# A change to a kernel

A Trainium2 kernel in raw Bass. Each change is traced through the code before it is run; then its result is given, and at the end why.

## The inputs

From the reference program:

~~~python
kernel_name = 'mk_perceiver_d1_seqx_r2_522e7c'
~~~

The reference program's inputs, by name, type and shape:

~~~text
x: float32 [1, 256, 512]
ctx_1024: float32 [1, 25088, 512]
L0_xattn_Wq: float32 [512, 512]
L0_xattn_Wk: float32 [512, 512]
L0_xattn_Wv: float32 [512, 512]
L0_xattn_gq: float32 [32]
L0_xattn_bq: float32 [32]
L0_xattn_gk: float32 [32]
L0_xattn_bk: float32 [32]
L0_xattn_Wp: float32 [512, 512]
L0_xattn_bp: float32 [512]
L0_attn_qkv_w: float32 [512, 1536]
L0_attn_qkv_b: float32 [1536]
L0_attn_out_w: float32 [512, 512]
L0_attn_out_b: float32 [512]
L0_ffn_ln_g: float32 [512]
L0_ffn_ln_b: float32 [512]
L0_ffn_router_w: float32 [512, 8]
L0_ffn_up_W: float32 [8, 512, 2048]
L0_ffn_up_b: float32 [8, 2048]
L0_ffn_down_W: float32 [8, 2048, 512]
L0_ffn_down_b: float32 [8, 512]
L0_ffn_spec0_W: float32 [2, 2048, 2048]
L0_ffn_spec0_b: float32 [2, 2048]
L0_ffn_ln0_g: float32 [2, 2048]
L0_ffn_ln0_b: float32 [2, 2048]
L0_ffn_spec1a_W: float32 [2, 2048, 1024]
L0_ffn_spec1a_b: float32 [2, 1024]
L0_ffn_spec1b_W: float32 [2, 1024, 2048]
L0_ffn_spec1b_b: float32 [2, 2048]
L0_ffn_ln1_g: float32 [2, 2048]
L0_ffn_ln1_b: float32 [2, 2048]
L0_ffn_spec2_W: float32 [2, 2048, 2048]
L0_ffn_spec2_b: float32 [2, 2048]
~~~

## The kernel

This version passes the check below. Parts that the changes do not touch are left out, as marked.

~~~python
from contextlib import ExitStack
import concourse.bass as bass
from concourse import mybir
TOK, C, H, D = 256, 512, 16, 32
NK = 25088
P = 128
TT, CT = TOK // P, C // P
KT = NK // P
HG = P // D
NG = H // HG
F, E, HALVES = 2048, 8, 2
FT = F // P
# ... lines 13 to 30 left out
OUT_TILES = {"up0": 16, "up1": 16, "up2": 16, "up3": 16, "spec0": 16, "spec1a": 8, "spec1b": 16,
             "spec2": 16, "down0": 0, "down1": 0, "down2": 0, "down3": 0}
NORMS = ["spec0", "spec1b"]
NORM_OUT = {"spec0": "h1", "spec1b": "h2"}
STEPS = {
# ... lines 36 to 40 left out
NORM_AFTER = {layer: norm for (layer, _), (step, norm) in STEPS.items() if step == "apply"}
def layer_chunks(name, kt):
    return (E // HALVES) if name.startswith("down") else OUT_TILES[name] * kt * P // CHUNK
ROOT_STEPS = 4
ROOT_OPS = 3 + 3 * ROOT_STEPS
CHUNKS = {n: layer_chunks(n, kt) for n, _, kt, *_ in LAYERS}
CHUNKS_HALF = sum(CHUNKS.values())
# ... lines 48 to 55 stand in the diff
    EARLY_BASE[_n] = sum(EARLY[m] for m in EARLY_BASE)
# ... lines 57 to 66 stand in the diff
for _n, _per in (("up_b", 4 * FT), ("spec0_b", FT), ("ln0_g", FT), ("ln0_b", FT), ("spec1a_b", 8),
                 ("spec1b_b", FT), ("ln1_g", FT), ("ln1_b", FT), ("spec2_b", FT)):
    COLS[_n] = (BIAS_COLS, _per)
    BIAS_COLS += 2 * _per
# ... lines 71 to 73 left out
def perceiver_block(nc, a, out, NKT=KT):
    f32, f32r = mybir.dt.float32, mybir.dt.float32r
    ALU, ACT, AX = mybir.AluOpType, mybir.ActivationFunctionType, mybir.AxisListType.X
    nq = (NKT - 4) // UNROLL
    life = ExitStack()
    with life:
        def sb(name, shape, dt=f32, scope=life):
            return scope.enter_context(nc.sbuf_tensor(name, shape, dt))
        def ps(name, shape, scope):
            return scope.enter_context(nc.psum_tensor(name, shape, f32))
        def sem(name):
            return life.enter_context(nc.semaphore(name))
        named = {}
        def once(name):
            if name not in named:
                named[name] = sem(name)
            return named[name]
# ... lines 91 to 93 left out
        wv = sb("wv", [P, CT, C], f32, setup)
        centre = sb("centre", [P, P], f32, setup)
        head_vecs = sb("head_vecs", [P, 4, D], f32, setup)
        x_t = sb("x_t", [P, CT, TOK], f32, setup)
        big = [sb(f"setup_big{i}", [P, TT, C], f32, setup) for i in range(2)]
        q_parts = sb("q_parts", [P, TT, H, 4, D], f32, setup)
# ... lines 100 to 111 left out
        xn = sb("x_norm", [P, TT, C])
        ident = sb("ident", [P, P])
        neg_half = sb("neg_half", [P, 1])
        stat = sb("stat", [P, 4, 32])
# ... lines 116 to 121 left out
        rows = sb("bias_rows", [P, 5, C], f32, early)
# ... lines 123 to 128 left out
        wk_hi = sb("wk_hi", [P, CT, C], f32r, attn)
        wk_lo = sb("wk_lo", [P, CT, C], f32r, attn)
        wv_hi = sb("wv_hi", [P, CT, C], f32r, attn)
        wv_lo = sb("wv_lo", [P, CT, C], f32r, attn)
        q4 = sb("q4", [P, H, TOK], f32r, attn)
# ... lines 134 to 142 left out
        zeros = probs[-1][:, 0:2].rearrange("p h t -> p (h t)")
        ident_r = sb("ident_r", [P, P], f32r, attn)
        psum_a = ExitStack()
        o_ps = ps("o_ps", [P, NG, TOK], psum_a)
        kv_ps = ps("kv_ps", [P, 2, C], psum_a)
        s_ps = ps("s_ps", [P, HG, TOK], psum_a)
        t_ps = ps("t_ps", [P, 2, C], psum_a)
# ... lines 150 to 158 left out
        mid_t = sb("mid_t", [P, CT, TOK], f32, mid)
        causal = sb("causal", [P, TOK + P], f32, mid)
        masked = [sb(f"masked{i}", [P, TOK + P], f32, mid) for i in range(8)]
        norm = sb("lin_norm", [P, CT, TOK], f32, mid)
# ... lines 163 to 166 left out
        po = ps("po", [P, 4, 512], psum_m)
        psum_m.close()
        ffn = ExitStack()
        hid = {n: (sb(f"{n}_hi", [P, FT, TOK], f32r, ffn), sb(f"{n}_lo", [P, FT, TOK], f32r, ffn))
               for n in ("h1", "h2")}
        pre = sb("pre", [P, FT, TOK], f32, ffn)
        stage = [sb(f"stage{i}", [P, TOK], f32, ffn) for i in range(4)]
        sq = [sb(f"sq{i}", [P, 4, TOK], f32, ffn) for i in range(2)]
# ... lines 175 to 180 stand in the diff
        rt = sb("router_tmp", [P, 8, TT, E], f32, ffn)
        lower = sb("lower", [P, E, E], f32, ffn)
        psum_f = ExitStack()
        y_ps = ps("y_ps", [P, TT, C], psum_f)
        f_ps = ps("f_ps", [P, 4, 512], psum_f)
        m_ps = ps("m_ps", [P, 2, 512], psum_f)
        psum_f.close()
        ffn.close()
        def as_rows(t):
# ... lines 190 to 195 stand in the diff
        k_sq_made, k_sum_made = sem("k_sq_made"), sem("k_sum_made")
        k_kept = sem("k_kept")
        k_var_made, k_dev_made = sem("k_var_made"), sem("k_dev_made")
        k_normed, k_hi_made, k_split = sem("k_normed"), sem("k_hi_made"), sem("k_split")
        t_made = sem("t_made")
        kt_even_made, kt_odd_made = sem("kt_even_made"), sem("kt_odd_made")
        s_made, probs_made, av_made = sem("s_made"), sem("probs_made"), sem("av_made")
        v_copied = sem("v_copied")
        w_in = [sem(f"w_in{i}") for i in range(RAW)]
# ... lines 205 to 211 stand in the diff
        sq_made, sq_summed, var_made = sem("sq_made"), sem("sq_summed"), sem("var_made")
        root_step, scaled = sem("root_step"), sem("scaled")
        applied = sem("applied")
        done = sem("done")
        def wait(eng, s, v):
            if not isinstance(v, int) or v > 0:
                eng.wait_ge(s, v)
        def n_of(it, r, per=1, more=0):
# ... lines 220 to 224 left out
        def at(half, per_half, q, per_q, more):
            v = half * per_half + more
            return v if isinstance(q, int) and q == 0 else v + q * per_q
        def one(t, i):
            return t[:, i] if isinstance(i, int) else t[:, bass.ds(i, 1)].rearrange("p o t -> p (o t)")
        def per_row(ap2, n):
            return ap2.unsqueeze(2).to_broadcast([ap2.shape[0], ap2.shape[1], n])
        def repeat(ap2, n):
            return ap2.unsqueeze(1).to_broadcast([ap2.shape[0], n, ap2.shape[1]])
# ... lines 234 to 242 left out
        def _(sp):
            for name, dst in (("x", x), ("wq", wq), ("wk", wk), ("wv", wv), ("head_vecs", head_vecs)):
                sp.dma_start(dst[:], a[name]).then_inc(once(name + "_in"), 16)
            def load_ctx(it, r):
                wait(sp, ctx_lo_made, n_of(it, r, 1, -3))
# ... lines 248 to 255 left out
            for name, dst in (("bias_rows", rows), ("out_w", out_w), ("ln_rows", lnv),
                              ("router_w", router_w), ("down_b", down_b), ("bias_cols", vec)):
                sp.dma_start(dst[:], a[name]).then_inc(once(name + "_in"), 16)
            sp.wait_ge(once("q4_made"), NG)
            for name, dst in (("wp", wp), ("qkv_w", qkv_w)):
                sp.dma_start(dst[:], a[name]).then_inc(once(name + "_in"), 16)
# ... lines 262 to 269 left out
            for i in range(4):
                sp.wait_ge(w_lo_made, HALVES * CHUNKS_HALF + (i - RAW + 1))
                sp.sem_inc(w_in[i % RAW], 16)
# ... lines 273 to 276 left out
        def _(pool):
            g = nc.gpsimd
            own, count = sem("pool_own"), [0]
            def link(ins):
                count[0] += 1
                ins.then_inc(own, 1)
                pool.wait_ge(own, count[0])
            def deviations(n, tag):
                pool.wait_ge(once(tag + "_var"), 1)
                g.tensor_tensor(stat[:, 2, 0:n], stat[:, 3, 0:n], neg_half[:].to_broadcast([P, n]),
                                ALU.pow).then_inc(once(tag + "_dev"), 1)
# ... lines 288 to 296 left out
            link(g.affine_select(out=c3, in_=c3, compare_op=ALU.is_ge, fill=0.0, base=D - 1,
                                 pattern=[[D, HG], [0, D]], channel_multiplier=-1))
            g.tensor_tensor(centre[:], centre[:], ident[:], ALU.add).then_inc(once("consts"), 1)
            for i in range(2):
                link(g.memset(k_hl[i][:].bitcast(f32), 0.0))
# ... lines 302 to 311 stand in the diff
                g.tensor_tensor(ctx_lo[r % 2][:], raw[r % 4][:], ctx_hi[r % 2][:].bitcast(f32),
                                ALU.subtract).then_inc(ctx_lo_made, 1)
            def deviation(it, r):
                pool.wait_ge(k_sum_made, n_of(it, r, 1, 1))
                g.tensor_tensor(k_var[:, 1], k_var[:, 0], k_eps[:].to_broadcast([P, H]), ALU.add)\
                    .then_inc(k_var_made, 1)
                pool.wait_ge(k_var_made, n_of(it, r, 1, 1))
                wait(pool, k_normed, n_of(it, r))
                g.tensor_tensor(k_var[:, 2], k_var[:, 1], neg_half[:].to_broadcast([P, H]), ALU.pow)\
                    .then_inc(k_dev_made, 1)
            def step(it, r, last=False):
                if not last:
# ... lines 324 to 336 stand in the diff
                link(g.affine_select(out=causal[:, first:first + n], in_=causal[:, first:first + n],
                                     compare_op=ALU.is_ge, fill=0.0, base=0, pattern=[[1, n]],
                                     channel_multiplier=-1))
            g.memset(ones[:], 1.0).then_inc(once("mid_consts"), 1)
            deviations(TT, "x1")
            pool.wait_ge(once("x1n_made"), TT)
            g.tensor_tensor(x[:], x[:], repeat(rows[:, 1], TT), ALU.add).then_inc(once("x1_offset"), 1)
# ... lines 344 to 351 left out
            pool.sem_inc(h_made, 4)
            def low_tiles(half, dst, base):
                def make(q):
                    for i in range(4):
                        pool.wait_ge(h_hi_made, at(half, TILES_HALF, q, 4, base + i + 1))
# ... lines 357 to 360 left out
            with pool.Fori(0, HALVES) as half:
                for name, kind, kt, src, dst, e, last in LAYERS:
# ... lines 363 to 366 left out
                    if name in NORM_AFTER:
                        norm = NORM_AFTER[name]
# ... lines 369 to 372 left out
        def _(act):
            s = nc.scalar
            def sigmoid(it, r, grp):
                act.wait_ge(s_made, n_of(it, r, NG, grp + 1))
                act.wait_ge(av_made, n_of(it, r, NG, grp + 1))
                s.activation(probs[grp][:], s_ps[:], ACT.Sigmoid).then_inc(probs_made, 1)
            def copy_turned(it, r, grp):
                act.wait_ge(t_made, n_of(it, r, NG, grp + 1))
                wait(act, s_made, n_of(it, r, NG, grp - 3))
# ... lines 382 to 384 left out
            def square(it, r):
                act.wait_ge(k_made, n_of(it, r, 1, 1))
                wait(act, k_sum_made, n_of(it, r))
# ... lines 388 to 392 left out
            def step(it, r, keys=True):
                if not (is_first(it, r, 0) or is_first(it, r, 1)):
                    sigmoid(it, r - 2, 2)
                    copy_turned(it, r - 2, 3)
                    sigmoid(it, r - 2, 3)
                if not is_first(it, r, 0):
                    copy_turned(it, r - 1, 0)
                if keys:
                    square(it, r)
                if not is_first(it, r, 0):
                    sigmoid(it, r - 1, 0)
                    copy_turned(it, r - 1, 1)
                    sigmoid(it, r - 1, 1)
                    copy_turned(it, r - 1, 2)
# ... lines 407 to 419 left out
            def high(half, q, base, i):
# ... lines 421 to 434 left out
            def column(key, half, q, per_q, more):
                first, per = COLS[key]
                i = at(half, per, q, per_q, first + more)
                return vec[:, i:i + 1] if isinstance(i, int) else vec[:, bass.ds(i, 1)]
            with act.Fori(0, HALVES) as half:
                for name, kind, kt, src, dst, e, last in LAYERS:
                    per = OUT_TILES[name] // layer_chunks(name, kt)
                    for q in quads(act, name, kt):
                        for i in range(4):
                            for j in range(per):
# ... lines 445 to 453 left out
                                if kind == "gelu":
                                    act.wait_ge(h_made, at(half, TILES_HALF, q, 4 * per,
# ... lines 456 to 462 left out
                    step, norm = STEPS.get((name, "end"), (None, None))
                    if step == "squares":
                        k0 = NORMS.index(norm)
                        for k in range(4):
                            act.wait_ge(centred, half * 8 + (4 * k0 + k + 1))
                            if k >= 2:
                                act.wait_ge(sq_summed, half * 8 + (4 * k0 + k - 1))
                            s.activation(sq[k % 2][:], pre[:, 4 * k:4 * k + 4], ACT.Square)\
                                .then_inc(sq_made, 1)
                    if step == "apply":
                        k0 = NORMS.index(norm)
                        with act.Fori(0, 4) as q:
                            act.wait_ge(scaled, at(half, 8, q, 1, 4 * k0 + 1))
                            for i in range(4):
                                act.wait_ge(h_made, at(half, TILES_HALF, q, 4, STAGE_BASE[norm] + i + 1))
# ... lines 478 to 483 left out
        def _(dve):
            v = nc.vector
            own, count = sem("dve_own"), [0]
            def link(ins):
                count[0] += 1
                ins.then_inc(own, 1)
                dve.wait_ge(own, count[0])
                return ins
            def low(half, q, base, i):
                dve.wait_ge(w_hi_made, at(half, CHUNKS_HALF, q, 4, base + i + 1))
                v.tensor_tensor(w_lo[i][:], w_raw[i % RAW][:], w_hi[i][:].bitcast(f32), ALU.subtract)\
                    .then_inc(w_lo_made, 1)
            def row_stats(src, tag):
# ... lines 497 to 499 left out
                v.tensor_scalar(stat[:, 3, 0:TT], row_mean[:, :, 1], 1e-5, None, ALU.add)\
                    .then_inc(once(tag + "_var"), 1)
                dve.wait_ge(once(tag + "_dev"), 1)
            def layernorm_rows(dst, src, tag):
                row_stats(src, tag)
# ... lines 505 to 561 stand in the diff
                else:
                    dve.wait_ge(raw_in[r % 4], it * 16 + 16 * (r // 4 + 1))
                wait(dve, v_made, n_of(it, r, 1, -1))
                v.tensor_copy(ctx_hi[r % 2][:], raw[r % 4][:]).then_inc(ctx_hi_made, 1)
            def copy_turned(it, r, grp):
                dve.wait_ge(t_made, n_of(it, r, NG, grp + 1))
                wait(dve, s_made, n_of(it, r, NG, grp - 3))
# ... lines 569 to 571 left out
            def copy_values(it, r):
                dve.wait_ge(v_made, n_of(it, r, 1, 1))
                wait(dve, av_made, n_of(it, r, NG))
                v.tensor_copy(v_sb[r % 2][:], kv_ps[:, 1]).then_inc(v_copied, 1)
            def sum_squares(it, r):
                dve.wait_ge(k_sq_made, n_of(it, r, 1, 1))
                v.tensor_reduce(k_var[:, 0], k_sq[:], AX, ALU.add).then_inc(k_sum_made, 1)
# ... lines 579 to 583 left out
            def split_keys(it, r):
                dve.wait_ge(k_normed, n_of(it, r, 1, 1))
                hi, lo = (k_hl[r % 2][:, :, i, 0:D - 1] for i in range(2))
                wait(dve, t_made, n_of(it, r, NG, -NG))
                v.tensor_copy(hi, k_n[:]).then_inc(k_hi_made, 1)
                dve.wait_ge(k_hi_made, n_of(it, r, 1, 1))
                v.tensor_tensor(lo, k_n[:], hi.bitcast(f32), ALU.subtract).then_inc(k_split, 1)
            def step(it, r, keys=True, more=True):
                if not is_first(it, r, 0):
                    normalise(it, r - 1)
                    split_keys(it, r - 1)
                if not (is_first(it, r, 0) or is_first(it, r, 1)):
                    copy_turned(it, r - 2, 3)
                if not is_first(it, r, 0):
                    copy_values(it, r - 1)
                if more:
                    high_part(it, r + 1)
                if not is_first(it, r, 0):
                    copy_turned(it, r - 1, 0)
                if keys:
                    sum_squares(it, r)
# ... lines 605 to 612 stand in the diff
                    step(it, r)
            step(nq, 2)
            step(nq, 3, more=False)
            step(nq, 4, keys=False, more=False)
            copy_turned(nq, 3, 3)
            dve.wait_ge(av_made, NG * (NKT + 1))
            v.tensor_copy(o_t[:, 0:2], o_ps[:, 0:2]).then_inc(once("attention_done"), 1)
            dve.wait_ge(once("x_offset"), 1)
# ... lines 621 to 624 left out
            for i in range(TT):
                dve.wait_ge(once("x1n_turned"), i + 1)
                v.tensor_copy(mid_t[:, :, i * P:(i + 1) * P],
                              po[:, i].rearrange("p (c t) -> p c t", c=CT)).then_inc(once("x1_t_made"), 1)
            low(0, 0, 0, 0)
            low(0, 0, 0, 1)
            for i in range(TT):
# ... lines 632 to 634 left out
                dve.sem_inc(once("qkv_copied"), 1)
# ... lines 636 to 641 left out
            for i in range(TT):
                dve.wait_ge(once("qk_turned"), i + 1)
                for k in range(2):
                    v.tensor_copy(qk_t[:, k, :, i * P:(i + 1) * P],
                                  po[:, 2 * i + k].rearrange("p (g t) -> p g t", g=NG))\
                        .then_inc(once("qk_t_made"), 1)
            dve.wait_ge(once("mid_consts"), 1)
            for h in range(H):
                dve.wait_ge(once("lin_scores"), h + 1)
# ... lines 651 to 663 stand in the diff
            dve.wait_ge(once("x1_offset"), 1)
            for i in range(TT):
                dve.wait_ge(once("self_made"), i + 1)
                v.tensor_tensor(x[:, i], x[:, i], pm[:, 2 + i], ALU.add).then_inc(once("x2_made"), 1)
# ... lines 668 to 672 left out
            for i in range(TT):
                link(v.scalar_tensor_tensor(nx[:, i], xn[:, i], row_mean[:, i, 0:1], lnv[:, 0],
                                            ALU.subtract, ALU.mult))
                v.scalar_tensor_tensor(nx[:, i], nx[:, i], stat[:, 2, i:i + 1], lnv[:, 1],
                                       ALU.mult, ALU.add).then_inc(once("nx_made"), 1)
            for i in range(TT):
                dve.wait_ge(once("nx_turned"), i + 1)
                v.tensor_copy(nx_t[:, :, i * P:(i + 1) * P],
                              f_ps[:, i].rearrange("p (c t) -> p c t", c=CT)).then_inc(once("nx_t_made"), 1)
            dve.wait_ge(once("nx_t_made"), TT)
            link(v.tensor_copy(hid["xn"][0][:], nx_t))
            v.tensor_tensor(hid["xn"][1][:], nx_t, hid["xn"][0][:].bitcast(f32), ALU.subtract)\
# ... lines 685 to 688 left out
            v.tensor_tensor(rt[:, 0], lg, per_row(rt[:, 2, :, 0], E), ALU.subtract)\
                .then_inc(once("logits_less_max"), 1)
            dve.wait_ge(once("router_exp"), 1)
            link(v.tensor_reduce(rt[:, 2, :, 0], rt[:, 1], AX, ALU.add))
# ... lines 693 to 698 stand in the diff
            link(v.tensor_tensor(cmp[0], others, mine, ALU.is_gt))
            link(v.tensor_tensor(cmp[1], others, mine, ALU.is_equal))
            link(v.tensor_tensor(cmp[1], cmp[1], lower[:].unsqueeze(1).to_broadcast(shape), ALU.mult))
            link(v.tensor_tensor(cmp[0], cmp[0], cmp[1], ALU.add))
            link(v.tensor_reduce(rt[:, 4], cmp[0], AX, ALU.add))
            link(v.tensor_scalar(rt[:, 4], rt[:, 4], 2.0, None, ALU.is_lt))
            link(v.tensor_tensor(rt[:, 5], rt[:, 4], rt[:, 3], ALU.mult))
            link(v.tensor_reduce(rt[:, 2, :, 0], rt[:, 5], AX, ALU.add))
            link(v.reciprocal(rt[:, 2, :, 1], rt[:, 2, :, 0]))
# ... lines 708 to 713 stand in the diff
                v.tensor_copy(gate[:, 4 * k:4 * k + 4],
# ... lines 715 to 731 stand in the diff
                readers = [l[0] for l in LAYERS if l[3] == dst]
                before = [n for n in readers if order.index(n) <= k]
                if before:
                    end = CHUNK_BASE[before[-1]] + CHUNKS[before[-1]]
                else:
                    end = CHUNK_BASE[readers[-1]] + CHUNKS[readers[-1]]
                    dve.wait_ge(w_used, half * end + 4)
                    return
                dve.wait_ge(w_used, half * CHUNKS_HALF + (4 + end))
            def normalisation(half, what):
                if what is None:
                    return
                step, norm = what
                k0 = NORMS.index(norm)
                var, root, scratch = moment[:, 1], moment[:, 2], moment[:, 3]
                if step == "mean":
                    dve.wait_ge(mean_made, half * 2 + (k0 + 1))
                    v.tensor_copy(moment[:, 0], m_ps[:, 0, 0:TOK]).then_inc(mean_copied, 1)
                    dve.wait_ge(mean_copied, half * 2 + (k0 + 1))
                    for k in range(4):
                        part = pre[:, 4 * k:4 * k + 4]
                        v.tensor_tensor(part, part, repeat(moment[:, 0], 4), ALU.subtract)\
                            .then_inc(centred, 1)
                if step == "squares":
                    for k in range(4):
                        dve.wait_ge(sq_made, half * 8 + (4 * k0 + k + 1))
                        v.tensor_reduce(sums[:, 1 + k], sq[k % 2][:].rearrange("p f t -> p t f"), AX,
                                        ALU.add).then_inc(sq_summed, 1)
                if step == "variance":
# ... lines 761 to 766 left out
                    dve.wait_ge(var_made, half * 2 + (k0 + 1))
# ... lines 768 to 776 left out
                    for k in range(4):
                        part = pre[:, 4 * k:4 * k + 4]
                        v.tensor_tensor(part, part, repeat(root, 4), ALU.mult).then_inc(scaled, 1)
                if step == "apply":
                    after = next(layer for layer, n in NORM_AFTER.items() if n == norm)
# ... lines 782 to 788 stand in the diff
                    for q in quads(dve, name, kt):
                        if kind == "gelu":
                            free(half, dst, name)
# ... lines 792 to 799 stand in the diff
                        if isinstance(q, int) and q == 0:
                            normalisation(half, STEPS.get((name, "four")))
                    if kind == "norm":
                        dve.wait_ge(f_read, half * TILES_HALF + (FILL_BASE[name] + FT + 4))
# ... lines 804 to 807 left out
            dve.wait_ge(w_used, 4 + HALVES * CHUNKS_HALF)
            v.tensor_tensor(x[:], x[:], y_ps[:], ALU.add).then_inc(once("result"), 1)
        @block.tensor
        def _(pe):
# ... lines 812 to 818 left out
            pe.wait_ge(once("consts"), 1)
            pe.wait_ge(once("wk_in"), 16)
            for c in range(CT):
                for b in range(CT):
                    dst = (t_ps[:, c % 2, b * P:(b + 1) * P] if c < 2 else
                           o_ps[:, 2 * (c % 2) + b // 2, (b % 2) * P:(b % 2 + 1) * P])
                    ins = t.matmul(dst, wk[:, b, c * P:(c + 1) * P], centre[:], start=True, stop=True)
            ins.then_inc(once("wk_centred"), 1)
            turn_rows(lambda c, i: s_ps[:, c, i * P:(i + 1) * P], xn, "xn_made", "xn_turned")
            pe.wait_ge(once("x_t_made"), 1)
            pe.wait_ge(once("wq_in"), 16)
            for i in range(TT):
                for c in range(CT):
# ... lines 832 to 855 stand in the diff
                ins = t.matmul(kv_ps[:, which], left[r % 2][:, c], right[:, c],
                               start=(c == 0 and n == 0), stop=(c == CT - 1 and n == 2))
                if c == CT - 1 and n == 2:
                    ins.then_inc((k_made, v_made)[which], 1)
            def projection(it, r, first, last):
                for m in range(first, last):
                    if m == 0:
                        pe.wait_ge(ctx_lo_made, n_of(it, r, 1, 1))
                        wait(pe, k_kept, n_of(it, r))
                    if m == 12:
                        wait(pe, v_copied, n_of(it, r))
                    project(it, r, m // 12, m % 12 // 3, m % 3)
            def turn_keys(it, r, grp):
                if grp == 0:
                    pe.wait_ge(k_split, n_of(it, r, 1, 1))
                wait(pe, kt_even_made, n_of(it, r, 2 * NG, 2 * (grp - 1)))
                wait(pe, kt_odd_made, n_of(it, r, 2 * NG, 2 * (grp - 1)))
                for n in range(HG // 2):
                    h = HG * grp + 2 * n
                    parts = k_hl[r % 2][:, h:h + 2].rearrange("p h a d -> p (h a d)")
# ... lines 876 to 878 left out
            def scores(it, r, grp):
                pe.wait_ge(kt_even_made, n_of(it, r, 2 * NG, 2 * (grp + 1)))
                pe.wait_ge(kt_odd_made, n_of(it, r, 2 * NG, 2 * (grp + 1)))
                wait(pe, probs_made, n_of(it, r, NG, grp))
# ... lines 883 to 886 left out
            def attend(it, r, grp):
                pe.wait_ge(probs_made, n_of(it, r, NG, grp + 1))
# ... lines 889 to 892 left out
                ins.then_inc(av_made, 1)
            QUARTER, BEFORE = 6, 4
            def step(it, r, project_it=True):
                for q in range(4):
                    a0, a1 = QUARTER * q, QUARTER * (q + 1)
                    half_way = a0 + BEFORE
                    if project_it:
                        projection(it, r, a0, half_way)
                    if not too_early(it, r, q - 2):
                        scores(it, *group(r, q - 2))
                    if project_it:
                        projection(it, r, half_way, a1)
                    if not too_early(it, r, q - 1):
                        turn_keys(it, *group(r, q - 1))
                    if not too_early(it, r, q - 3):
                        attend(it, *group(r, q - 3))
            def group(r, q):
# ... lines 910 to 916 stand in the diff
                    step(it, r)
            step(nq, 2)
            step(nq, 3)
            step(nq, 4, project_it=False)
# ... lines 921 to 935 left out
            for i in range(TT):
                pe.wait_ge(once("x1_t_made"), i + 1)
                wait(pe, once("qkv_copied"), i)
# ... lines 939 to 943 left out
            pe.sem_inc(w_used, 2)
# ... lines 945 to 951 left out
            def lin_scores(h):
                grp, first = h // HG, D * (h % HG)
                q, k = (qk_t[first:first + D, i, grp] for i in range(2))
                pe.wait_ge(once("qk_t_made"), 2 * TT)
                wait(pe, once("lin_masked"), h - 3)
                t.matmul(pm[:, h % 4, 0:TOK], k[:, 0:P], q, start=True, stop=True)
                t.matmul(pm[:, h % 4, TOK:TOK + P], k[:, P:TOK], q[:, P:TOK], start=True, stop=True)\
                    .then_inc(once("lin_scores"), 1)
            def lin_values(grp):
                pe.wait_ge(once("lin_masked"), HG * (grp + 1))
                first = (grp % 2) * TOK
                for i in range(TT):
                    for j in range(2):
                        for h in range(HG):
                            head = HG * grp + h
                            left = ones[:] if j else qkv[:, i, 2 * C + D * head:2 * C + D * (head + 1)]
                            ins = t.matmul(po[D * h:D * h + D, 2 * j + grp // 2, first + i * P:first + TOK],
                                           left, masked[head % 8][:, i * TOK:TOK + i * P],
                                           start=(i == 0), stop=(i == TT - 1), skip_group_check=True)
                ins.then_inc(once("lin_used"), 1)
            pe.wait_ge(once("mid_consts"), 1)
            for h in range(HG):
                lin_scores(h)
            for grp in range(NG):
                if grp + 1 < NG:
# ... lines 977 to 983 stand in the diff
                    ins = t.matmul(pm[:, 2 + i], mid_t[:, c, i * P:(i + 1) * P], out_w[:, c],
                                   start=(c == 0), stop=(c == CT - 1))
                ins.then_inc(once("self_made"), 1)
            turn_rows(lambda c, i: f_ps[:, i, c * P:(c + 1) * P], nx, "nx_made", "nx_turned")
            pe.wait_ge(once("nx_t_made"), TT)
            pe.wait_ge(once("router_w_in"), 16)
            for i in range(TT):
                for c in range(CT):
                    ins = t.matmul(m_ps[:, 0, i * E:(i + 1) * E], nx_t[:, c, i * P:(i + 1) * P],
                                   router_w[:, c], start=(c == 0), stop=(c == CT - 1))
            ins.then_inc(once("logits"), 1)
            pe.wait_ge(once("gates"), 1)
# ... lines 996 to 1007 stand in the diff
            pe.wait_ge(once("gates_copied"), 2)
            def moments(half, what):
                step, norm = what or (None, None)
                k0 = NORMS.index(norm) if norm else 0
                if step == "mean":
                    pe.wait_ge(pre_summed, half * 2 + (k0 + 1))
                    t.matmul(m_ps[:, 0, 0:TOK], mean_w[:], sums[:, 0], start=True, stop=True)\
                        .then_inc(mean_made, 1)
                if step == "variance":
                    for k in range(4):
                        pe.wait_ge(sq_summed, half * 8 + (4 * k0 + k + 1))
# ... lines 1019 to 1021 left out
            with pe.Fori(0, HALVES) as half:
                for name, kind, kt, src, dst, e, last in LAYERS:
                    s_hi, s_lo = hid[src]
                    per = OUT_TILES[name] // layer_chunks(name, kt)
# ... lines 1026 to 1031 left out
                    for q in quads(pe, name, kt):
                        for i in range(4):
                            pe.wait_ge(w_lo_made, at(half, CHUNKS_HALF, q, 4, CHUNK_BASE[name] + i + 1))
# ... lines 1035 to 1043 left out
                            for j in range(per):
                                n = i * per + j
                                slot = n % 4
                                pe.wait_ge(f_read, at(half, TILES_HALF, q, 4 * per, FILL_BASE[name] + n + 1))
# ... lines 1048 to 1058 left out
                            ins.then_inc(w_used, 1)
# ... lines 1060 to 1083 left out
    for half in range(HALVES):
        for name, kind, kt, src, dst, e, last in LAYERS:
# ... lines 1086 to 1120 left out
~~~

## The check

Each version is built for the chip and then run in the instruction-level simulator with its race detector on. The run must end, and the outputs must be finite and agree with the reference within bounds. A version can fail by a data race, a semaphore race, a deadlock, NaN or inf, wrong values, a read of memory that it has not written, or a refusal by the build. The simulator fills memory that was never written with NaN and refuses most reads of bytes that still belong to an earlier tile.

## Change 1, to the kernel above

~~~diff
--- before.py
+++ after.py
@@ -48,8 +48,8 @@
 TILES_HALF = sum(OUT_TILES.values())
 EARLY = {n: max(0, OUT_TILES[n] - CHUNKS[n]) for n in CHUNKS}
 EARLY_HALF = sum(EARLY.values())
-CHUNK_BASE, FILL_BASE, EARLY_BASE, STAGE_BASE, GATED_BASE = {}, {}, {}, {}, {}
-_stage = _gated = 0
+CHUNK_BASE, FILL_BASE, EARLY_BASE, STAGE_BASE = {}, {}, {}, {}
+_stage = 0
 for _n, _kind, _kt, _src, _dst, _e, _last in LAYERS:
     CHUNK_BASE[_n] = sum(CHUNKS[m] for m in CHUNK_BASE)
     FILL_BASE[_n] = sum(OUT_TILES[m] for m in FILL_BASE)
@@ -57,10 +57,6 @@
     for _m in ([_n] if _kind == "gelu" else []) + ([NORM_AFTER[_n]] if _n in NORM_AFTER else []):
         STAGE_BASE[_m] = _stage
         _stage += OUT_TILES[_m]
-        if _last or _m in NORMS:
-            GATED_BASE[_m] = _gated
-            _gated += OUT_TILES[_m]
-GATED_HALF = _gated
 SOURCE = {"spec0": "up0", "spec1a": "up1", "spec1b": "spec1a", "spec2": "up2",
           "down0": "spec0", "down1": "spec1b", "down2": "spec2", "down3": "up3"}
 COLS, BIAS_COLS = {}, 0
@@ -175,6 +171,8 @@
         hid["xn"] = (sb("xn_hi", [P, CT, TOK], f32r, ffn), sb("xn_lo", [P, CT, TOK], f32r, ffn))
         gate = sb("gate", [P, E, TOK], f32, ffn)
         gate_t = sb("gate_t", [E, TOK], f32, ffn)
+        gate_parts = sb("gate_parts", [E, 2, TOK], f32r, ffn)
+        pick = sb("pick", [E, E], f32r, ffn)
         mean_w = sb("mean_w", [P, P], f32, ffn)
         moment = sb("moment", [P, 4, TOK], f32, ffn)
         sums = sb("sums", [P, 5, TOK], f32, ffn)
@@ -190,6 +188,7 @@
             return t.rearrange("p a b -> p (a b)").rearrange("p (t c) -> p t c", t=TT)
         nx_t, nx = pre[:, 0:CT], as_rows(pre[:, 8:12])
         cmp = [pre[:, 4 + i, 0:TT * E * E].rearrange("p (t e f) -> p t e f", t=TT, e=E) for i in range(2)]
+        q_turned_in = [s_ps[:], t_ps[:].rearrange("p a (b c) -> p (a b) c", b=2)]
         raw_in = [sem(f"raw_in{i}") for i in range(4)]
         ctx_hi_made, ctx_lo_made = sem("ctx_hi_made"), sem("ctx_lo_made")
         k_made, v_made = sem("k_made"), sem("v_made")
@@ -205,7 +204,6 @@
         w_hi_made, w_lo_made, w_used = sem("w_hi_made"), sem("w_lo_made"), sem("w_used")
         f_made = sem("f_made")
         f_read = sem("f_read")
-        gated = sem("gated")
         h_hi_made, h_made = sem("h_hi_made"), sem("h_made")
         pre_summed, mean_made = sem("pre_summed"), sem("mean_made")
         mean_copied, centred = sem("mean_copied"), sem("centred")
@@ -302,10 +300,6 @@
                 link(g.memset(k_hl[i][:, :, 0, D - 1:D].bitcast(f32), 1.0))
             g.memset(zeros, 0.0).then_inc(once("zeros_made"), 1)
             deviations(TT, "x")
-            deviations(TT * H, "q")
-            pool.wait_ge(once("xn_made"), TT)
-            pool.wait_ge(once("bias_rows_in"), 16)
-            g.tensor_tensor(x[:], x[:], repeat(rows[:, 0], TT), ALU.add).then_inc(once("x_offset"), 1)
             def low_part(it, r):
                 pool.wait_ge(ctx_hi_made, n_of(it, r, 1, 1))
                 wait(pool, v_made, n_of(it, r, 1, -1))
@@ -324,13 +318,18 @@
                     low_part(it, r + 1)
                 deviation(it, r)
             low_part(0, 0)
-            step(0, 0)
+            low_part(0, 1)
+            deviations(TT * H, "q")
+            deviation(0, 0)
             step(0, 1)
             with pool.Fori(0, nq) as it:
                 for r in range(2, 6):
                     step(it, r)
             step(nq, 2)
             step(nq, 3, last=True)
+            pool.wait_ge(once("xn_made"), TT)
+            pool.wait_ge(once("bias_rows_in"), 16)
+            g.tensor_tensor(x[:], x[:], repeat(rows[:, 0], TT), ALU.add).then_inc(once("x_offset"), 1)
             pool.wait_ge(once("attention_done"), 2)
             link(g.memset(causal[:], 1.0))
             for first, n in ((0, TOK), (TOK, P)):
@@ -505,57 +504,19 @@
                 for i in range(TT):
                     v.tensor_scalar(dst[:, i], src[:, i], row_mean[:, i, 0:1], stat[:, 2, i:i + 1],
                                     ALU.subtract, ALU.mult).then_inc(once(tag + "n_made"), 1)
-            def layernorm(dst, src, cen, sqr, eps, tag):
+            def layernorm(dst, src, cen, sqr, eps, tag, meanwhile):
                 n, w = dst.shape[1], dst.shape[2]
                 link(v.tensor_reduce(stat[:, 1, 0:n], src, AX, ALU.add))
                 link(v.tensor_scalar(stat[:, 0, 0:n], stat[:, 1, 0:n], 1.0 / w, None, ALU.mult))
                 link(v.tensor_tensor(cen, src, per_row(stat[:, 0, 0:n], w), ALU.subtract))
+                dve.sem_inc(once(tag + "_read"), 1)
                 link(v.tensor_tensor(sqr, cen, cen, ALU.mult))
                 link(v.tensor_reduce(stat[:, 1, 0:n], sqr, AX, ALU.add))
                 v.tensor_scalar(stat[:, 3, 0:n], stat[:, 1, 0:n], 1.0 / w, eps, ALU.mult, ALU.add)\
                     .then_inc(once(tag + "_var"), 1)
+                meanwhile()
                 dve.wait_ge(once(tag + "_dev"), 1)
                 link(v.tensor_tensor(dst, cen, per_row(stat[:, 2, 0:n], w), ALU.mult))
-            dve.wait_ge(once("consts"), 1)
-            link(v.tensor_copy(ident_r[:], ident[:]))
-            dve.wait_ge(once("x_in"), 16)
-            layernorm_rows(xn, x, "x")
-            dve.wait_ge(once("wv_in"), 16)
-            link(v.tensor_copy(wv_hi[:], wv[:]))
-            v.tensor_tensor(wv_lo[:], wv[:], wv_hi[:].bitcast(f32), ALU.subtract)\
-                .then_inc(once("wv_split"), 1)
-            dve.wait_ge(once("xn_turned"), TT)
-            v.tensor_copy(x_t[:], s_ps[:]).then_inc(once("x_t_made"), 1)
-            dve.wait_ge(once("wk_centred"), 1)
-            for c in range(CT):
-                wk_ps = (t_ps[:, c % 2] if c < 2 else
-                         o_ps[:, 2 * (c % 2):2 * (c % 2) + 2].rearrange("p g t -> p (g t)"))
-                link(v.tensor_copy(wk_hi[:, c], wk_ps))
-                link(v.tensor_tensor(wk_lo[:, c], wk_ps, wk_hi[:, c].bitcast(f32), ALU.subtract))
-            dve.sem_inc(once("wk_split"), 1)
-            dve.wait_ge(once("q_made"), 1)
-            heads = [b[:].rearrange("p t (h d) -> p (t h) d", h=H) for b in big]
-            qn, tmp = heads
-            layernorm(qn, kv_ps[:].rearrange("p t (h d) -> p (t h) d", h=H), qn, tmp, 1e-5, "q")
-            dve.wait_ge(once("head_vecs_in"), 16)
-            gq, bq, gk, bk = (repeat(head_vecs[:, i], TT * H) for i in range(4))
-            link(v.tensor_tensor(qn, qn, gq, ALU.mult))
-            link(v.tensor_tensor(qn, qn, bq, ALU.add))
-            link(v.tensor_scalar(big[0][:], big[0][:], float(D) ** -0.5, None, ALU.mult))
-            link(v.tensor_tensor(tmp, qn, bk, ALU.mult))
-            link(v.tensor_reduce(stat[:, 0, 0:TT * H], tmp, AX, ALU.add))
-            link(v.tensor_tensor(qn, qn, gk, ALU.mult))
-            link(v.tensor_tensor(tmp[:, :, 0:D - 1], qn[:, :, 0:D - 1],
-                                 qn[:, :, D - 1:D].to_broadcast([P, TT * H, D - 1]), ALU.subtract))
-            link(v.tensor_copy(tmp[:, :, D - 1], stat[:, 0, 0:TT * H]))
-            parts = q_parts[:].rearrange("p t h a d -> p (t h) a d")
-            link(v.tensor_copy(parts[:, :, 0].bitcast(f32r), tmp))
-            link(v.tensor_tensor(parts[:, :, 2], tmp, parts[:, :, 0], ALU.subtract))
-            link(v.tensor_copy(parts[:, :, 1], parts[:, :, 0]))
-            v.tensor_copy(parts[:, :, 3], parts[:, :, 2]).then_inc(once("q_split"), 1)
-            for grp in range(NG):
-                dve.wait_ge(once("q_turned"), grp + 1)
-                v.tensor_copy(q4[:, HG * grp:HG * grp + HG], s_ps[:]).then_inc(once("q4_made"), 1)
             def high_part(it, r):
                 if isinstance(it, int):
                     dve.wait_ge(raw_in[r % 4], 16 * (it + r // 4 + 1))
@@ -605,8 +566,49 @@
                 if not is_first(it, r, 0):
                     copy_turned(it, r - 1, 1)
                     copy_turned(it, r - 1, 2)
+            dve.wait_ge(once("consts"), 1)
+            link(v.tensor_copy(ident_r[:], ident[:]))
+            dve.wait_ge(once("x_in"), 16)
+            layernorm_rows(xn, x, "x")
+            dve.wait_ge(once("wv_in"), 16)
+            link(v.tensor_copy(wv_hi[:], wv[:]))
+            v.tensor_tensor(wv_lo[:], wv[:], wv_hi[:].bitcast(f32), ALU.subtract)\
+                .then_inc(once("wv_split"), 1)
+            dve.wait_ge(once("xn_turned"), TT)
+            v.tensor_copy(x_t[:], s_ps[:]).then_inc(once("x_t_made"), 1)
+            dve.wait_ge(once("wk_centred"), 1)
+            for c in range(CT):
+                wk_ps = (t_ps[:, c % 2] if c < 2 else
+                         o_ps[:, 2 * (c % 2):2 * (c % 2) + 2].rearrange("p g t -> p (g t)"))
+                link(v.tensor_copy(wk_hi[:, c], wk_ps))
+                link(v.tensor_tensor(wk_lo[:, c], wk_ps, wk_hi[:, c].bitcast(f32), ALU.subtract))
+            dve.sem_inc(once("wk_split"), 1)
             high_part(0, 0)
-            step(0, 0)
+            high_part(0, 1)
+            dve.wait_ge(once("q_made"), 1)
+            heads = [b[:].rearrange("p t (h d) -> p (t h) d", h=H) for b in big]
+            qn, tmp = heads
+            layernorm(qn, kv_ps[:].rearrange("p t (h d) -> p (t h) d", h=H), qn, tmp, 1e-5, "q",
+                      lambda: sum_squares(0, 0))
+            dve.wait_ge(once("head_vecs_in"), 16)
+            gq, bq, gk, bk = (repeat(head_vecs[:, i], TT * H) for i in range(4))
+            link(v.tensor_tensor(qn, qn, gq, ALU.mult))
+            link(v.tensor_tensor(qn, qn, bq, ALU.add))
+            link(v.tensor_scalar(big[0][:], big[0][:], float(D) ** -0.5, None, ALU.mult))
+            link(v.tensor_tensor(tmp, qn, bk, ALU.mult))
+            link(v.tensor_reduce(stat[:, 0, 0:TT * H], tmp, AX, ALU.add))
+            link(v.tensor_tensor(qn, qn, gk, ALU.mult))
+            link(v.tensor_tensor(tmp[:, :, 0:D - 1], qn[:, :, 0:D - 1],
+                                 qn[:, :, D - 1:D].to_broadcast([P, TT * H, D - 1]), ALU.subtract))
+            link(v.tensor_copy(tmp[:, :, D - 1], stat[:, 0, 0:TT * H]))
+            parts = q_parts[:].rearrange("p t h a d -> p (t h) a d")
+            link(v.tensor_copy(parts[:, :, 0].bitcast(f32r), tmp))
+            link(v.tensor_tensor(parts[:, :, 2], tmp, parts[:, :, 0], ALU.subtract))
+            link(v.tensor_copy(parts[:, :, 1], parts[:, :, 0]))
+            v.tensor_copy(parts[:, :, 3], parts[:, :, 2]).then_inc(once("q_split"), 1)
+            for grp in range(NG):
+                dve.wait_ge(once("q_turned"), grp + 1)
+                v.tensor_copy(q4[:, HG * grp:HG * grp + HG], q_turned_in[grp % 2]).then_inc(once("q4_made"), 1)
             step(0, 1)
             with dve.Fori(0, nq) as it:
                 for r in range(2, 6):
@@ -651,13 +653,13 @@
                 wait(dve, once("lin_used"), h // HG - 1)
                 v.tensor_tensor(masked[h % 8][:], pm[:, h % 4, 0:TOK + P], causal[:], ALU.mult)\
                     .then_inc(once("lin_masked"), 1)
-            for k in range(2):
-                dve.wait_ge(once("lin_used"), 2 * k + 2)
-                both = slice(2 * k, 2 * k + 2)
-                values, weights = (po[:, 2 * j + k].rearrange("p (g t) -> p g t", g=2) for j in range(2))
-                link(v.tensor_scalar(norm[:, both], weights, 1e-6, None, ALU.add))
-                link(v.reciprocal(norm[:, both], norm[:, both]))
-                v.tensor_tensor(mid_t[:, both], values, norm[:, both], ALU.mult)\
+            for grp in range(NG):
+                dve.wait_ge(once("lin_used"), grp + 1)
+                values, weights = (po[:, 2 * j + grp // 2, (grp % 2) * TOK:(grp % 2 + 1) * TOK]
+                                   for j in range(2))
+                link(v.tensor_scalar(norm[:, grp], weights, 1e-6, None, ALU.add))
+                link(v.reciprocal(norm[:, grp], norm[:, grp]))
+                v.tensor_tensor(mid_t[:, grp], values, norm[:, grp], ALU.mult)\
                     .then_inc(once("lin_t_made"), 1)
             low(0, 0, 0, 2)
             low(0, 0, 0, 3)
@@ -693,6 +695,7 @@
             link(v.reciprocal(rt[:, 2, :, 1], rt[:, 2, :, 0]))
             link(v.tensor_tensor(rt[:, 3], rt[:, 1], per_row(rt[:, 2, :, 1], E), ALU.mult))
             dve.wait_ge(once("router_consts"), 1)
+            v.tensor_copy(pick[:], ident[0:E, 0:E])
             shape = [P, TT, E, E]
             mine = rt[:, 3].unsqueeze(3).to_broadcast(shape)
             others = rt[:, 3].unsqueeze(2).to_broadcast(shape)
@@ -708,6 +711,9 @@
             v.tensor_tensor(rt[:, 5], rt[:, 5], per_row(rt[:, 2, :, 1], E), ALU.mult)\
                 .then_inc(once("gates"), 1)
             dve.wait_ge(once("gates_turned"), 1)
+            link(v.tensor_copy(gate_parts[:, 0], m_ps[0:E, 1, 0:TOK]))
+            v.tensor_tensor(gate_parts[:, 1], m_ps[0:E, 1, 0:TOK], gate_parts[:, 0].bitcast(f32),
+                            ALU.subtract).then_inc(once("gate_split"), 1)
             v.tensor_copy(gate_t[:], m_ps[0:E, 1, 0:TOK]).then_inc(once("gate_t_made"), 1)
             for k in range(2):
                 dve.wait_ge(once("gates_spread"), k + 1)
@@ -715,17 +721,18 @@
                               f_ps[:, 2 * k:2 * k + 2].rearrange("p a (b c) -> p (a b) c", b=2))\
                     .then_inc(once("gates_copied"), 1)
             dve.wait_ge(once("gates_copied"), 2)
-            def high_tile(half, q, per_q, name, dst, e, last, n, gates_before):
+            def high_tile(half, q, per_q, name, dst, e, last, n):
                 if name in NORMS:
                     dve.wait_ge(applied, at(half, 2 * FT, q, per_q, FT * e + n + 1))
                 else:
                     dve.wait_ge(f_read, at(half, TILES_HALF, q, per_q, FILL_BASE[name] + n + 1 + 4))
-                tile = stage[n % 4][:]
+                tile, high = stage[n % 4][:], one(hid[dst][0], q * per_q + n)
                 if last:
-                    v.tensor_tensor(tile, tile, one(gate, half * (E // 2) + e), ALU.mult)\
-                        .then_inc(gated, 1)
-                    dve.wait_ge(gated, at(half, GATED_HALF, q, per_q, gates_before + n + 1))
-                v.tensor_copy(one(hid[dst][0], q * per_q + n), tile).then_inc(h_hi_made, 1)
+                    factor = one(gate, half * (E // 2) + e)
+                    v.tensor_tensor(high, tile, factor, ALU.mult)
+                    v.tensor_tensor(tile, tile, factor, ALU.mult).then_inc(h_hi_made, 1)
+                else:
+                    v.tensor_copy(high, tile).then_inc(h_hi_made, 1)
             def free(half, dst, name):
                 order = [l[0] for l in LAYERS]
                 k = order.index(name)
@@ -782,7 +789,7 @@
                     with dve.Fori(0, 4) as q:
                         free(half, NORM_OUT[norm], after)
                         for i in range(4):
-                            high_tile(half, q, 4, norm, NORM_OUT[norm], k0, True, i, GATED_BASE[norm])
+                            high_tile(half, q, 4, norm, NORM_OUT[norm], k0, True, i)
             with dve.Fori(0, HALVES) as half:
                 for name, kind, kt, src, dst, e, last in LAYERS:
                     per = OUT_TILES[name] // layer_chunks(name, kt)
@@ -792,8 +799,7 @@
                         for i in range(4):
                             if kind == "gelu":
                                 for j in range(per):
-                                    high_tile(half, q, 4 * per, name, dst, e, last, i * per + j,
-                                              GATED_BASE.get(name))
+                                    high_tile(half, q, 4 * per, name, dst, e, last, i * per + j)
                             low(half, q, CHUNK_BASE[name] + 4, i)
                             if i == 1:
                                 normalisation(half, STEPS.get((name, "second")))
@@ -832,24 +838,6 @@
                     ins = t.matmul(kv_ps[:, i], x_t[:, c, i * P:(i + 1) * P], wq[:, c],
                                    start=(c == 0), stop=(c == CT - 1))
             ins.then_inc(once("q_made"), 1)
-            pe.wait_ge(once("q_split"), 1)
-            for grp in range(NG):
-                wait(pe, once("q4_made"), grp)
-                for h in range(HG):
-                    for i in range(TT):
-                        ins = t.transpose(s_ps[:, h, i * P:(i + 1) * P],
-                                          q_parts[:, i, HG * grp + h].rearrange("p a d -> p (a d)"),
-                                          ident[:])
-                ins.then_inc(once("q_turned"), 1)
-            pe.wait_ge(once("zeros_made"), 1)
-            pe.wait_ge(once("wk_split"), 1)
-            for i in range(2):
-                ins = t.matmul(o_ps[:, 2 * i:2 * i + 2].rearrange("p g t -> p (g t)"), zeros[:, 0:P],
-                               zeros, start=True, stop=True)
-            ins.then_inc(av_made, NG)
-            pe.wait_ge(once("wv_split"), 1)
-            pe.wait_ge(once("q4_made"), NG)
-            pe.sem_inc(w_used, 2)
             def project(it, r, which, c, n):
                 hi, lo = ((wk_hi, wk_lo), (wv_hi, wv_lo))[which]
                 left, right = ((ctx_hi, hi), (ctx_lo, hi), (ctx_hi, lo))[n]
@@ -910,7 +898,26 @@
                 return r - 1 + q // 4, q % 4
             def too_early(it, r, q):
                 return isinstance(it, int) and 4 * it + r - 1 + q // 4 < 0
+            pe.wait_ge(once("zeros_made"), 1)
+            pe.wait_ge(once("wk_split"), 1)
+            for i in range(2):
+                ins = t.matmul(o_ps[:, 2 * i:2 * i + 2].rearrange("p g t -> p (g t)"), zeros[:, 0:P],
+                               zeros, start=True, stop=True)
+            ins.then_inc(av_made, NG)
+            pe.wait_ge(once("wv_split"), 1)
+            pe.wait_ge(once("q_read"), 1)
             projection(0, 0, 0, 24)
+            pe.wait_ge(once("q_split"), 1)
+            for grp in range(NG):
+                wait(pe, once("q4_made"), grp - 1)
+                for h in range(HG):
+                    for i in range(TT):
+                        ins = t.transpose(q_turned_in[grp % 2][:, h, i * P:(i + 1) * P],
+                                          q_parts[:, i, HG * grp + h].rearrange("p a d -> p (a d)"),
+                                          ident[:])
+                ins.then_inc(once("q_turned"), 1)
+            pe.wait_ge(once("q4_made"), NG)
+            pe.sem_inc(w_used, 2)
             step(0, 1)
             with pe.Fori(0, nq) as it:
                 for r in range(2, 6):
@@ -977,7 +984,7 @@
                     for h in range(HG):
                         lin_scores(HG * (grp + 1) + h)
                 lin_values(grp)
-            pe.wait_ge(once("lin_t_made"), 2)
+            pe.wait_ge(once("lin_t_made"), NG)
             pe.wait_ge(once("out_w_in"), 16)
             for i in range(TT):
                 for c in range(CT):
@@ -996,12 +1003,15 @@
             for i in range(TT):
                 ins = t.transpose(m_ps[0:E, 1, i * P:(i + 1) * P], rt[:, 5, i], ident[:])
             ins.then_inc(once("gates_turned"), 1)
-            pe.wait_ge(once("gate_t_made"), 1)
+            pe.wait_ge(once("gate_split"), 1)
             for e in range(E):
-                ins = t.matmul(f_ps[:, e // 2, (e % 2) * TOK:(e % 2 + 1) * TOK],
-                               ident[0:E, e:e + 1].to_broadcast([E, P]), gate_t[:], start=True, stop=True)
+                for part in range(2):
+                    ins = t.matmul(f_ps[:, e // 2, (e % 2) * TOK:(e % 2 + 1) * TOK],
+                                   pick[:, e:e + 1].to_broadcast([E, P]), gate_parts[:, part],
+                                   start=(part == 0), stop=(part == 1))
                 if e % 4 == 3:
                     ins.then_inc(once("gates_spread"), 1)
+            pe.wait_ge(once("gate_t_made"), 1)
             pe.wait_ge(once("down_b_in"), 16)
             for i in range(TT):
                 t.matmul(y_ps[:, i], gate_t[:, i * P:(i + 1) * P], down_b[:], start=True, stop=True)
~~~

### Trace

1. Hunks in order.
   - Constants: `GATED_BASE`, `_gated`, `GATED_HALF` go.
   - Buffers: `gate_parts` [8,2,256] and `pick` [8,8], both f32r, in the `ffn` scope (about 2 KiB per partition).
   - `q_turned_in`: views of `s_ps` and `t_ps`, each [128,4,256].
   - Semaphore `gated` goes.
   - Pool: `deviations(TT * H, "q")` moves after two `low_part` calls; `step(0, 0)` is split; the `x_offset` add moves behind the attention loop.
   - Vector: `layernorm` gains `q_read` and `meanwhile`; setup moves below the helpers; `high_part(0, 0)` and `(0, 1)` precede the wait on `q_made`.
   - Vector: the linear-attention normalisation goes from two bank pairs to four groups, on `po`, `norm`, `mid_t`, `lin_used`, `lin_t_made`.
   - Vector: router split into `gate_parts`, `pick`, `gate_split`; `high_tile` multiplies twice.
   - Tensor: `projection(0, 0, 0, 24)` precedes the q transposes, which alternate between `s_ps` and `t_ps`; it waits `lin_t_made` at NG; gate spread takes two f32r parts.

2. Does the new setup order form a cycle? Vector runs `high_part(0, 0)` and `high_part(0, 1)`, whose `v_made` thresholds are at most 0, so `ctx_hi_made` reaches 2. Pool runs both `low_part` calls, so `ctx_lo_made` reaches 2. The tensor queue has issued the q projection, then waits `zeros_made`, `wk_split`, `wv_split`, `q_read`. Vector increments `q_read` after the linked `cen` subtraction, so the projection proceeds, `k_made` reaches 1, ScalarE's `square(0, 0)` follows, and `sum_squares(0, 0)` inside `meanwhile()` gets `k_sq_made`. Pool then finds `q_var` already incremented and gives `q_dev`. No cycle in the printed lines. The unprinted SP lines 248 to 255 and ScalarE lines 407 to 419 decide whether contexts 0 and 1 load before SP waits on `q4_made`, and whether ScalarE waits on `w_used` before its first square; neither can be settled.

3. Can `projection(0, 0, 0, 24)` overwrite q in `kv_ps`? The two readers of `src` are the first `tensor_reduce` and the subtraction into `cen`; both are linked before `dve.sem_inc(once(tag + "_read"), 1)`. The later steps read `cen`. The line `pe.wait_ge(once("q_read"), 1)` closes it.

4. Do the alternating transposes overwrite an uncopied group? Groups 0 and 1 use `s_ps` and `t_ps` with thresholds -1 and 0, hence no wait. Group 2 waits `q4_made` 1 before reusing `s_ps`; group 3 waits 2 before reusing `t_ps`. Earlier contents are covered: `x_t_made` was awaited for `s_ps`, `wk_split` for `t_ps`. The two views are separate 4 KiB tensors of two banks each, so a copy and the next group's writes use different banks. `pe.wait_ge(once("q4_made"), NG)` closes the handover to `step(0, 1)`.

5. Do moved counts still match? Old vector `step(0, 0)` amounted to `high_part(0, 1)` and `sum_squares(0, 0)`; both occur once. Old pool `step(0, 0)` was `low_part(0, 1)` and `deviation(0, 0)`; both remain. The `x_offset` add still follows `xn_made` and precedes vector's wait on `x_offset`. Vector issues its `attention_done` copy before that wait, while pool waits for `attention_done` only after the add. These counts close.

6. Normalisation, with numbers. Tensor writes `po[D * h:D * h + D, 2 * j + grp // 2, first + i * P:first + TOK]`, where `first = (grp % 2) * TOK`. `po` is [128,4,512] fp32, so each middle index is one 2 KiB bank. Groups 0 and 1 share banks 0 and 2; groups 2 and 3 share banks 1 and 3. The old `dve.wait_ge(once("lin_used"), 2 * k + 2)` gave 2 and 4, so both groups of a bank were finished before its read. The new wait is `grp + 1`: 1, 2, 3, 4.

7. Does another wait restore that order? For groups 0 and 1, yes. All 16 masked products precede the new loop, and head 12 waits `lin_used` at 12 // 4 - 1 = 2. Banks 0 and 2 are finished when group 0 is read, and groups 2 and 3 write elsewhere.

8. For group 2, vector waits `lin_used` 3, which `lin_values(2)` gives. Tensor goes straight on to `lin_values(3)`, since at `grp` 3 the `if grp + 1 < NG` branch is skipped. Its only printed gate is `pe.wait_ge(once("lin_masked"), HG * (grp + 1))`, at 16. Vector supplied that sixteenth increment before any normalisation. Nothing makes `lin_values(3)` wait for vector's group 2 reads, or those reads wait for `lin_used` 4. Tensor writes columns 256 to 511 of banks 1 and 3 while vector may read columns 0 to 255 of the same banks.

9. Do disjoint columns or partitions save it? The bytes are disjoint, but the Trainium skill, "PSUM — Partial Sum Buffer", states that a TensorE write and a VectorE read in one bank and 32-partition quadrant collide even at disjoint columns, and that software must guard by bank and quadrant. The four heads of `lin_values(3)` write partitions 0 to 127 and vector reads all of them, so every quadrant is shared. Both `tensor_scalar(norm[:, grp], weights, ...)` (bank 3) and `tensor_tensor(mid_t[:, grp], values, ...)` (bank 1) are exposed. Tensor has 16 matmuls in group 3, so the window is not empty. Group 0 and 1 arithmetic may delay vector, but a delay is not an ordering. This is an unordered PSUM bank conflict.

10. Does the final consumer count agree? Four groups give four increments of `lin_t_made`, and tensor waits NG = 4. That protects `mid_t` but not the bank reads.

11. Router operands: `gate_parts[:, 0]` is linked before its remainder, and `gate_split` follows both. `pick` is written earlier on the vector queue, with several linked operations after it. The stationary [8,128] and moving [8,256] operands are f32r, output 256 fp32 columns. Each pair closes with start then stop before the other half-bank starts, so clearing written-bits is harmless. `gate_t_made` is awaited before the bias matmul.

12. `high_tile`: is the unsignalled first multiply safe? It reads `tile` and writes `high`; the second writes `tile` and increments `h_hi_made`. There is no read of a fresh result between them. "VectorE: DVE Perf Modes" describes a pipeline flush between operations, but warns that this is no data-visibility fence for read-after-write; the pair here is write-after-read. Publishing `high` through the second instruction's increment rests on in-order completion and remains a lesser risk. The product rounded into `high` has the same source values as before.

13. Ranking: the group 2 read beside the group 3 write is the first demonstrable missing edge; the `high_tile` pair comes later and is weaker. The unprinted SP and ScalarE lines could matter earlier but show no fault. The forecast is a race report on `po` banks 1 and 3, unless the schedule keeps them apart and the detector judges only actual overlap.

Verdict before the run: it fails with a data race (chance of passing: 27 in 100).

### Result

The version failed with a data race.

~~~text
PsumBankConflict: PSUM bank conflict (core 0): DVE READ(po) and the earlier PE WRITE(po) both use PSUM bank 7, partitions 0-31, and nothing orders them: the earlier instruction is PE instruction #12759 and engine DVE is only synchronized with PE instructions through #12746.
Prior Instruction I-5848 :  PE Matmult out=[dt.float32@po_set+1920:[[2048, 32], [1, 128]]] in=[dt.float32@masked4_set+256:[[384, 128], [1, 128]], dt.float32@ones_set:[[32, 128], [1, 32]]] start_tensor_calc=False stop_tensor_calc=True tile_size=(128, 32) tile_position=(0, 0) 
Current Instruction I-3596 : DVE TensorScalarPtr wait:S[lin_used]>=3 out=[dt.float32@lin_norm_set+512:[[1024, 128], [1, 256]]] in=[dt.float32@po_set+1536:[[2048, 128], [1, 256]], 0.000001] op0=AluOpType.add reverse0=False op1=AluOpType.bypass reverse1=False apply_transpose=False is_tensor_scalar_addr=False is_scalar_tensor_tensor=False is_tensor_tensor_scan=False negate_second_output=False  update:S[dve_own]++1
~~~

## Trying a fix

Step 8 found this. PE #12759 is the thirteenth matmul after #12746: masked4, head 12, `po` offset 1920. The DVE read at 1536, waiting `lin_used` 3, shares bank 7. The added wait `grp + 1` must cover both groups of a bank pair: 2, 2, 4, 4.

~~~diff
--- before.py
+++ after.py
@@ -655,5 +655,5 @@
                     .then_inc(once("lin_masked"), 1)
             for grp in range(NG):
-                dve.wait_ge(once("lin_used"), grp + 1)
+                dve.wait_ge(once("lin_used"), 2 * (grp // 2) + 2)
                 values, weights = (po[:, 2 * j + grp // 2, (grp % 2) * TOK:(grp % 2 + 1) * TOK]
                                    for j in range(2))
~~~

Groups 0 and 1 now wait for 2, groups 2 and 3 for 4, so both writers of each bank pair have finished before either read, of weights or of values. `lin_values(3)` needs only `lin_masked` 16, supplied before this loop, so no cycle arises, and `lin_t_made` still reaches NG. The remaining risk is a later fault that this one hid, in the router split or the double multiply of `high_tile`. Chance of passing: 87 in 100.

The patched version passed the check.

The pass confirms the added wait: both groups of a bank pair now finish before either is read. It cures the fault, though the patched version was not run on a chip. Vector again waits at the old loop's counts, 2 and 4, so the overlap of group 2's normalisation with group 3's products is given up; per-group arithmetic and the NG increments of `lin_t_made` stay. Giving each group its own `po` bank is another place to mend, but a group's values and weights would then share that bank. With `start=(i == 0)` kept, the loop over `j` in `lin_values` would have to go outside the loop over `i`: otherwise the `start` of the weights clears the written-bits of the values in each quadrant, and the second matmul of the values overwrites where it should add.

## Why change 1 failed

The deciding rule is that a TensorE write and a VectorE read in one bank and quadrant collide even at disjoint columns; it comes from the PSUM skill page, and the check enforces it. Before the change, `2 * k + 2` made vector wait for both writers of a bank. By that page, on a chip the read could return wrong data and the run end with an error if the two overlap in time.

The trace in hindsight. The forecast was right, and for the right cause. Steps 8 and 9 decided it and hold: the missing order, then the bank rule.

Step 2 rested on left-out SP and ScalarE lines. The patched version keeps that setup order, so its pass settles the absence of a deadlock there in the simulator. Step 12's lesser risk, the unsignalled first multiply in `high_tile`, is unchanged in the patched version and passes the check; that settles nothing about the chip. Step 13's hedge about a detector that needs actual overlap is answered: the message reports the missing ordering.

To carry over. When a wait is loosened to let a consumer start on one part earlier, map each part to its PSUM bank and quadrant and check that the consumer's reads are ordered against every access, read or write, that another engine makes there, also at other columns.
